# A change to a kernel

A Trainium2 kernel in raw Bass. Each change is traced through the code before it is run; then its result is given, and at the end why.

## The inputs

From the reference program:

~~~python
kernel_name = 'mk_early_fusion_d2_tok_img768_r4_703fcb'
~~~

The reference program's inputs, by name, type and shape:

~~~text
x: float32 [16, 3, 96, 96]
txt: float32 [16, 32, 192]
L0_tok_W: float32 [192, 768]
L0_attn_norm_scale: float32 [192]
L0_attn_norm_bias: float32 [192]
L0_attn_W_attn: float32 [192, 576]
L0_attn_b_attn: float32 [576]
L0_attn_W_proj: float32 [192, 192]
L0_attn_b_proj: float32 [192]
L0_attn_sinks: float32 [12]
L0_attn_rezero: float32 [1]
L0_ffn_Wr: float32 [16, 192]
L0_ffn_W1: float32 [16, 192, 768]
L0_ffn_b1: float32 [16, 768]
L0_ffn_W2: float32 [16, 768, 192]
L0_ffn_b2: float32 [16, 192]
L1_attn_qkv_weight: float32 [576, 192]
L1_attn_qkv_bias: float32 [576]
L1_attn_proj_weight: float32 [192, 192]
L1_attn_proj_bias: float32 [192]
L1_ffn_enc_w: float32 [192, 64]
L1_ffn_enc_b: float32 [64]
L1_ffn_sw_w: float32 [64, 8]
L1_ffn_sw_b: float32 [8]
L1_ffn_w1: float32 [8, 192, 64]
L1_ffn_b1: float32 [8, 64]
L1_ffn_w2: float32 [8, 64, 192]
L1_ffn_b2: float32 [8, 192]
~~~

## The kernel

This version passes the check below. Parts that the changes do not touch are left out, as marked.

~~~python
from contextlib import ExitStack
import concourse.bass as bass
from concourse import mybir
ALU = mybir.AluOpType
ACT = mybir.ActivationFunctionType
F32 = mybir.dt.float32
BF16 = mybir.dt.bfloat16
AX_X = mybir.AxisListType.X
P = 128
B = 16
NPATCH = 36
NTXT = 32
T = NPATCH + NTXT
C = 192
C1 = C - P
HEADS = 12
HD = C // HEADS
# ... lines 18 to 20 left out
PF = 6
# ... lines 22 to 27 stand in the diff
MASKED = -1.0e30
def fusion_kernel(nc, t, out):
    with ExitStack() as ctx:
        def sb(name, shape, dt=F32):
            return ctx.enter_context(nc.sbuf_tensor(name, shape, dt))
        def sem(name):
            return ctx.enter_context(nc.semaphore(name))
        bank = [ctx.enter_context(nc.psum_tensor(f"bank{i}", [P, 512], F32)) for i in range(8)]
        ident = sb("ident", [P, P])
# ... lines 37 to 42 left out
        patches = sb("patches", [P, PF, B // 2, P])
# ... lines 44 to 54 left out
        enc_w0, enc_w1 = sb("enc_w0", [P, R1]), sb("enc_w1", [C1 + 1, R1])
        sw_w = sb("sw_w", [R1 + 1, E1])
        f1_w0, f1_w1 = sb("f1_w0", [P, E1 * R1]), sb("f1_w1", [C1 + 1, E1 * R1])
# ... lines 58 to 64 stand in the diff
        mean, rstd = sb("mean", [T, B]), sb("rstd", [T, B])
        xn = sb("xn", [T, C])
        xT0, xT1 = sb("xT0", [P, T]), sb("xT1", [C1 + 1, T])
# ... lines 68 to 80 left out
        XT0, XT1 = sb("XT0", [P, B * T]), sb("XT1", [C1 + 1, B * T])
        encT = sb("encT", [R1 + 1, T])
        lg = sb("lg", [T, B, E0])
        r1, r2, r3 = (sb(f"route{i}", [T, B, E0]) for i in range(3))
        one_hot1 = sb("one_hot1", [T, B, E1])
        oneT = sb("oneT", [E1, B * T])
# ... lines 87 to 103 stand in the diff
             "filled", "patch_ps", "patch_sb", "stats_done", "sqrt_done", "ln_step", "ln_done", "xn_done", "xT_ps",
# ... lines 105 to 107 left out
        (f_xT_ps, f_xT_sb, f_hadd, f_enc_ps, f_enc_sb, f_log_ps, f_route, f_exp, gate_done,
         f_hid_ps, f_hid_sb, f_y_ps, f_acc, oneT_ps, oneT_sb, oneTc_sb, mask_ps, gm_done, yout_done) = (sem(x) for x in (
# ... lines 110 to 115 stand in the diff
            (qkv_w0[0][:, :], t["qkv0"][0:P]), (qkv_w1[0][0:C1, :], t["qkv0"][P:C]), (qkv_w1[0][C1:C1 + 1, :], t["bqkv0"]),
# ... lines 117 to 119 left out
            (mask_in[:, :], t["mask"]), (sel_in[:, :], t["sel"]),
# ... lines 121 to 127 stand in the diff
            (sw_w[0:R1, :], t["sww"]), (sw_w[R1:R1 + 1, :], t["swb"]),
# ... lines 129 to 155 stand in the diff
        @block.gpsimd
        def _(pool):
            nc.gpsimd.memset(qk[:, :, :], 0.0).then_inc(filled, 1)
            nc.gpsimd.memset(kT[:, :, :, :], 0.0).then_inc(filled, 1)
            nc.gpsimd.memset(v_all[:, :, :, :], 1.0).then_inc(filled, 1)
            nc.gpsimd.memset(xT1[:, :], 1.0).then_inc(filled, 1)
# ... lines 162 to 169 stand in the diff
                    pool.wait_ge(qkT_ps, b)
                nc.gpsimd.tensor_tensor(qk[:, :, 0:HD], rope_a[:, :, :], rope_b[:, :, :],
                                        ALU.add).then_inc(qk_done, 1)
            rope_add(0)
            with pool.Fori(1, B) as b:
                rope_add(b)
# ... lines 176 to 188 stand in the diff
                act.wait_ge(ln_step, 10 * k + 5)
                nc.scalar.activation(lnv[:, 5, :], lnv[:, 4, :], ACT.Sqrt).then_inc(sqrt_done, 1)
            def attention(l):
                base = l * B
                def evac_qk(b):
                    act.wait_ge(qkT_ps, base + b + 1)
                    act.wait_ge(s_ps, base + b)
                    nc.scalar.copy(qT[2 * SLOT:P, :, :], bank[3][2 * SLOT:P, 0:NG * T]).then_inc(q_sb, 1)
# ... lines 197 to 199 left out
                def evac_x(b):
# ... lines 201 to 207 left out
                    else:
                        nc.scalar.copy(xT0[:, :], bank[0][:, 0:T]).then_inc(xT_sb, 1)
# ... lines 210 to 246 left out
                with act.Fori(3, B) as s:
# ... lines 248 to 254 stand in the diff
            sqrt_var(1)
            def keep_x0(b):
                act.wait_ge(xT_ps, B + b + 1)
# ... lines 258 to 283 stand in the diff
            def keep_x1(b):
                act.wait_ge(xT_ps, 3 * B + b + 1)
                act.wait_ge(f_enc_ps, b)
                nc.scalar.copy(XT0[:, bass.ds(b * T, T)], bank[0][:, 0:T]).then_inc(f_xT_sb, 1)
                nc.scalar.copy(XT1[0:C1, bass.ds(b * T, T)], bank[0][0:C1, T:2 * T]).then_inc(f_xT_sb, 1)
                act.wait_ge(f_enc_ps, b + 1)
                act.wait_ge(f_log_ps, B + b)
                nc.scalar.copy(encT[0:R1, :], bank[1][0:R1, 0:T]).then_inc(f_enc_sb, 1)
# ... lines 292 to 307 stand in the diff
                nc.vector.bn_stats(stats[:, b, :], h[:, b, :]).then_inc(stats_done, 1)
            def ln(k, rows):
                dve.wait_ge(stats_done, rows)
                n = 10 * k
                add, sub, mul = ALU.add, ALU.subtract, ALU.mult
                nc.vector.tensor_tensor(lnv[:, 0, :], stats[:, :, 1], stats[:, :, 4], add).then_inc(ln_step, 1)
                nc.vector.tensor_tensor(lnv[:, 1, :], stats[:, :, 1], stats[:, :, 4], sub).then_inc(ln_step, 1)
                nc.vector.tensor_tensor(lnv[:, 3, :], stats[:, :, 2], stats[:, :, 5], add).then_inc(ln_step, 1)
# ... lines 316 to 318 left out
                nc.vector.tensor_scalar(lnv[:, 6, :], lnv[:, 3, :], 1.0 / C, EPS, mul, add).then_inc(ln_done, 1)
                dve.wait_ge(ln_done, 2 * k + 2)
                dve.wait_ge(ln_step, n + 4)
                nc.vector.tensor_tensor(lnv[:, 4, :], lnv[:, 6, :], lnv[:, 2, :], add).then_inc(ln_step, 1)
# ... lines 323 to 327 left out
                nc.vector.tensor_tensor(lnv[:, 2, :], lnv[:, 1, :], lnv[:, 5, :], add).then_inc(ln_step, 1)
# ... lines 329 to 338 left out
            def attention(l):
# ... lines 340 to 350 left out
                def row_max(b):
# ... lines 352 to 362 left out
                    for j in range(2):
                        ins = nc.vector.tensor_tensor(
# ... lines 365 to 393 left out
                def weigh(b):
# ... lines 395 to 405 left out
                    nc.vector.tensor_tensor(o[:, :, :], x[:, :, 0:HD],
                                            rden[:, :].unsqueeze(2).to_broadcast([T, HEADS, HD]),
                                            ALU.mult).then_inc(o_done, 1)
# ... lines 409 to 424 left out
                with dve.Fori(3, B - 1) as s:
                    step(s)
# ... lines 427 to 436 stand in the diff
                dve.wait_ge(patch_ps, i + 1)
# ... lines 438 to 443 left out
            attention(0)
# ... lines 445 to 460 stand in the diff
            dve.wait_ge(f_exp, 1)
            nc.vector.tensor_reduce(rs[1][:, :], r1[:, :, :], AX_X, ALU.add).then_inc(f_route, 1)
            dve.wait_ge(f_route, 3)
            nc.vector.reciprocal(rs[2][:, :], rs[1][:, :]).then_inc(f_route, 1)
# ... lines 465 to 507 stand in the diff
            normalise(0, 3 * B)
            with dve.Fori(1, B) as b:
                normalise(b, 3 * B + b)
# ... lines 511 to 547 stand in the diff
            mm = nc.tensor.matmul
            def product(dst, pairs, last):
                for i, (lhsT, rhs) in enumerate(pairs):
                    ins = mm(dst, lhsT, rhs, start=(i == 0), stop=(i == len(pairs) - 1))
                if last is not None:
                    ins.then_inc(last, 1)
            def turn_x(b, n, frees):
                pe.wait_ge(xn_done, n)
                for free, free_at in frees:
                    if not isinstance(free_at, int) or free_at > 0:
                        pe.wait_ge(free, free_at)
                nc.tensor.transpose(bank[0][:, 0:T], xn[:, 0:P], ident[0:T, 0:T])
                nc.tensor.transpose(bank[0][0:C1, T:2 * T], xn[:, P:C], ident[0:T, 0:T]).then_inc(xT_ps, 1)
            def attention(l):
                base = l * B
                def turn_qk(b):
# ... lines 564 to 569 left out
                    for g in range(2 * NG):
                        ins = nc.tensor.transpose(bank[3][:, g * T:(g + 1) * T],
# ... lines 572 to 574 left out
                def turn_p(b):
                    pe.wait_ge(e_done, base + b + 1)
                    pe.wait_ge(pT_sb, 2 * (base + b))
                    for i in range(HEADS):
                        ins = nc.tensor.transpose(bank[6 + i // 6][0:T, (i % 6) * T:(i % 6 + 1) * T], sc[:, i, :],
# ... lines 580 to 587 left out
                def scores(b):
# ... lines 589 to 592 left out
                    for g, a, z, half in parts:
                        col = (4 * g + a) * T - half * HALF
                        first = (g, a) in ((0, 0), (1, 2))
                        ins = mm(bank[4 + half][0:T, col:col + (z - a) * T], qT[:, g, :],
                                 kT[:, g, a:z, :].rearrange("p h t -> p (h t)"), start=True, stop=(l == 1),
                                 skip_group_check=True)
                        if l == 0:
                            ins = mm(bank[4 + half][0:T, col:col + (z - a) * T], ident16[:, :],
# ... lines 601 to 614 left out
                def values(b):
# ... lines 616 to 618 left out
                    for i in range(HEADS):
                        c = C + i * (HD + 1)
                        ins = mm(bank[2][0:T, c:c + HD + 1], pT[:, i, :], v_all[:, b, i, :], start=True, stop=True)
# ... lines 622 to 642 left out
                with pe.Fori(3, B) as s:
                    step(s)
# ... lines 645 to 651 stand in the diff
                product(bank[i % 2][0:100, 0:C], [(patches[:, c, i, 0:100], w_tok[:, c, :]) for c in range(PF)], patch_ps)
# ... lines 653 to 700 stand in the diff
            def route1(b):
                pe.wait_ge(f_enc_sb, b + 1)
# ... lines 703 to 718 stand in the diff
                    ins = nc.tensor.transpose(bank[g % 2][0:E1, j * T:(j + 1) * T], one_hot1[:, 4 * g + j, :], ident[0:T, 0:T])
                ins.then_inc(oneT_ps, 1)
            pe.wait_ge(oneT_sb, 4)
# ... lines 722 to 728 stand in the diff
                for c in range(RC):
                    pe.wait_ge(gm_done, g * RC + max(c - 1, 0))
                    product(bank[4 + c % 2][:, 0:G4], [(sel16[:, c, :], oneTc16[:, :])], mask_ps)
                pe.wait_ge(gm_done, (g + 1) * RC)
# ... lines 733 to 740 left out
def _layout(inputs):
# ... lines 742 to 765 left out
    ang = np.outer(np.arange(T, dtype=np.float32),
                   (1.0 / np.float32(10000.0) ** (np.arange(0, HD, 2, dtype=np.float32) / HD)).astype(np.float32))
    cos, sin = np.cos(ang).astype(np.float32), np.sin(ang).astype(np.float32)
    d["rope_c"] = f(np.repeat(cos, 2, axis=1))
# ... lines 770 to 776 stand in the diff
# ... lines 777 to 792 left out
~~~

## The check

Each version is built for the chip and then run in the instruction-level simulator with its race detector on. The run must end, and the outputs must be finite and agree with the reference within bounds. A version can fail by a data race, a semaphore race, a deadlock, NaN or inf, wrong values, a read of memory that it has not written, or a refusal by the build. The simulator fills memory that was never written with NaN and refuses most reads of bytes that still belong to an earlier tile.

## Change 1, to the kernel above

~~~diff
--- before.py
+++ after.py
@@ -22,6 +22,15 @@
 E0, F0 = 16, 768
 E1, R1 = 8, 64
 FC = F0 // P
+TOK = B * T
+TOPK = 2
+S = P
+NBLK = (TOPK * TOK + E0 * (S - 1)) // S
+NPICK = TOPK * B
+MAXB = -(-TOK // S)
+ROUND = 12582912.0
+U32 = mybir.dt.uint32
+I32 = mybir.dt.int32
 RC = E1 * R1 // P
 G4 = 4 * T
 EPS = 1e-5
@@ -58,7 +67,6 @@
         f1_w2 = sb("f1_w2", [P, RC, C])
         f1_b2 = sb("f1_b2", [E1, C])
         sel16 = sb("sel16", [E1, RC, P], BF16)
-        expert_no = sb("expert_no", [T, E0])
         h = sb("h", [T, B, C])
         stats = sb("stats", [T, B, 6])
         lnv = sb("lnv", [T, 8, B])
@@ -87,17 +95,54 @@
         oneTc = sb("oneTc", [E1, G4])
         oneTc16 = sb("oneTc16", [E1, G4], BF16)
         rs = [sb(f"rs{i}", [T, B]) for i in range(4)]
-        gate = sb("gate", [T, B, E0])
+        iota = sb("iota", [P, P])
+        tri_in = sb("tri_in", [T, T])
+        tri16, ones16 = sb("tri16", [T, T], BF16), sb("ones16", [T, T], BF16)
+        tick = sb("tick", [1, 1])
+        tok1, pad = sb("tok1", [T, 1]), sb("pad", [P, 1])
+        pad1 = sb("pad1", [P, 1])
+        pick = [sb(f"pick{k}", [T, B, E0]) for k in range(TOPK)]
+        gates = sb("gates", [T, TOPK, B])
+        picks16 = sb("picks16", [T, B, E0], BF16)
+        total, run_a, run_b = (sb(x, [T, B, E0]) for x in ("total", "run_a", "run_b"))
+        limits = sb("limits", [T, MAXB])
+        over = sb("over", [T, E0, MAXB])
+        nblk, blk_a, blk_b, first_slot = (sb(x, [T, E0]) for x in ("nblk", "blk_a", "blk_b", "first_slot"))
+        place = sb("place", [T, B, E0])
+        slot, blk_of, in_blk = (sb(x, [T, TOPK, B]) for x in ("slot", "blk_of", "in_blk"))
+        in_hot = sb("in_hot", [T, NPICK, S], BF16)
+        blk_hot = sb("blk_hot", [T, NPICK, NBLK], BF16)
+        named = sb("named", [T, NPICK, 2, NBLK], BF16)
+        passed = sb("passed", [1, NBLK, E0])
+        expert_f = sb("expert_f", [1, NBLK])
+        expert_i = sb("expert_i", [1, NBLK], I32)
+        who = sb("who", [P, 2, NBLK])
+        wt = [sb(f"wt{i}", [P, NBLK]) for i in range(4)]
+        row_in, row_out = sb("row_in", [P, NBLK], U32), sb("row_out", [P, NBLK], U32)
+        idx_in = [sb(f"idx_in{i}", [P, 1], U32) for i in range(2)]
+        idx_out = [sb(f"idx_out{i}", [P, 1], U32) for i in range(2)]
+        xg = [sb(f"xg{i}", [P, C]) for i in range(2)]
+        xs0 = [sb(f"xs0_{i}", [P, S]) for i in range(2)]
+        xs1 = [sb(f"xs1_{i}", [C1 + 1, S]) for i in range(2)]
         w1a = [sb(f"w1a{i}", [P, F0]) for i in range(2)]
         w1b = [sb(f"w1b{i}", [C1 + 1, F0]) for i in range(2)]
         w2a = [sb(f"w2a{i}", [P, FC, C]) for i in range(2)]
-        b2a = [sb(f"b2a{i}", [1, C]) for i in range(2)]
-        ones_row = sb("ones_row", [1, T])
-        hT = [sb(f"hT{i}", [P, FC, G4]) for i in range(2)]
-        gm = sb("gm", [P, RC, G4])
+        b2a = [sb(f"b2a{i}", [P, C]) for i in range(2)]
+        hb = [sb(f"hb{i}", [P, FC, S]) for i in range(2)]
+        ys = [sb(f"ys{i}", [P, C]) for i in range(2)]
+        xn_all = sb("xn_all", [T, B, C])
         yout = sb("yout", [T, B, C])
-        const_in, moe_in0, moe_in1, out_sent = (sem(x) for x in ("const_in", "moe_in0", "moe_in1", "out_sent"))
-        moe_in = [moe_in0, moe_in1]
+        yk = [yout, xn_all]
+        pixels = patches[:, :, :, :].rearrange("p c i n -> p (c i n)")
+        hid, gm = (pixels[:, i * RC * G4:(i + 1) * RC * G4].rearrange("p (c n) -> p c n", c=RC) for i in range(2))
+        const_in, ln_stored, picks_in, out_sent = (sem(x) for x in ("const_in", "ln_stored", "picks_in", "out_sent"))
+        w_in = [sem(f"w_in{i}") for i in range(2)]
+        x_in = [sem(f"x_in{i}") for i in range(2)]
+        y_out = [sem(f"y_out{i}") for i in range(2)]
+        (ln_kept, pick_done, count_ps, sort_step, who_ready, who_ps, rows_ready, idx_set, xg_ps, xs_sb, hid_ps, hid_sb, who_part,
+         blk_ps, ys_done, moe_done) = (sem(x) for x in (
+             "ln_kept", "pick_done", "count_ps", "sort_step", "who_ready", "who_ps", "rows_ready", "idx_set", "xg_ps",
+             "xs_sb", "hid_ps", "hid_sb", "who_part", "blk_ps", "ys_done", "moe_done"))
         (filled, patch_ps, patch_sb, stats_done, sqrt_done, ln_step, ln_done, xn_done, xT_ps, xT_sb, qkv_ps, v_sb,
          rope_mul, qk_done, qkT_ps, q_sb, k_sb, s_ps, top_raw, top_done, s_sub, e_done, sink_done, pT_ps, pT_sb, o_ps,
          den_done, rden_done, o_done, oT_ps, oT_sb, y_ps, h_done) = (sem(x) for x in (
@@ -110,6 +155,8 @@
              "f_xT_ps", "f_xT_sb", "f_hadd", "f_enc_ps", "f_enc_sb", "f_log_ps", "f_route", "f_exp", "gate_done",
              "f_hid_ps", "f_hid_sb", "f_y_ps", "f_acc", "oneT_ps", "oneT_sb", "oneTc_sb", "mask_ps", "gm_done",
              "yout_done"))
+        ln_rows = nc.dram_tensor("ln_rows", (TOK, C), F32, kind="Internal").ap()
+        y_rows = nc.dram_tensor("y_rows", (TOPK * TOK + S, C), F32, kind="Internal").ap()
         consts = [
             (w_tok[:, :, :], t["wtokT"]), (patches[:, :, :, :], t["patchT"]), (ident[:, :], t["ident"]),
             (h[NPATCH:T, :, :], t["txt"].rearrange("b n c -> n b c")),
@@ -121,7 +168,8 @@
             (proj_w0[0][:, :], t["proj0"][0:P]), (proj_w1[0][0:C1, :], t["proj0"][P:C]), (proj_w1[0][C1:C1 + 1, :], t["bproj0"]),
             (sinks[:, :], t["sinks"].to_broadcast([T, HEADS])), (rezero[:, :], t["rezero"].to_broadcast([T, 1])),
             (router0[:, :], t["wrT"][0:P]), (router1[:, :], t["wrT"][P:C]),
-            (expert_no[:, :], t["expert_no"].to_broadcast([T, E0])),
+            (iota[:, :], t["iota"].to_broadcast([P, P])), (tri_in[:, :], t["tri"]),
+            (tok1[:, :], t["tok1"]), (pad[:, :], t["pad"]),
             (qkv_w0[1][:, :], t["qkv1"][0:P]), (qkv_w1[1][0:C1, :], t["qkv1"][P:C]), (qkv_w1[1][C1:C1 + 1, :], t["bqkv1"]),
             (proj_w0[1][:, :], t["proj1"][0:P]), (proj_w1[1][0:C1, :], t["proj1"][P:C]), (proj_w1[1][C1:C1 + 1, :], t["bproj1"]),
             (enc_w0[:, :], t["encw"][0:P]), (enc_w1[0:C1, :], t["encw"][P:C]), (enc_w1[C1:C1 + 1, :], t["encb"]),
@@ -129,27 +177,43 @@
             (f1_w0[:, :], t["f1w1"][0:P]), (f1_w1[0:C1, :], t["f1w1"][P:C]), (f1_w1[C1:C1 + 1, :], t["f1b1"]),
             (f1_w2[:, :, :], t["f1w2"].rearrange("(c p) n -> p c n", p=P)), (f1_b2[:, :], t["f1b2"]),
         ]
+        FILLS = 10
         ALL_IN = 16 * len(consts)
+        def blk(m, k):
+            return 2 * m + k, k % 2, m + k // 2 + 1
+        def positive(x):
+            return not isinstance(x, int) or x > 0
         block = ctx.enter_context(nc.Block())
         @block.sync
         def _(sp):
             for dst, src in consts:
                 sp.dma_start(dst, src).then_inc(const_in, 16)
-            def load_expert(p, e, free):
-                if free is not None:
-                    sp.wait_ge(f_y_ps, free)
+            sp.wait_ge(ln_kept, B)
+            sp.dma_start(ln_rows.rearrange("(b t) c -> t b c", b=B), xn_all[:, :, :]).then_inc(ln_stored, 16)
+            def load_weights(m, k):
+                j, p, u = blk(m, k)
+                if positive(j - 1):
+                    sp.wait_ge(blk_ps, j - 1)
+                    sp.wait_ge(ys_done, j - 1)
+                e = sp.value_load(expert_i[0:1, bass.ds(j, 1)], min_val=0, max_val=E0 - 1)
                 w1 = t["w1"][bass.ds(e, 1), :, :].rearrange("o k f -> (o k) f")
                 w2 = t["w2"][bass.ds(e, 1), :, :].rearrange("o (c p) n -> (o p) c n", p=P)
-                sp.dma_start(w1a[p][:, :], w1[0:P]).then_inc(moe_in[p], 16)
-                sp.dma_start(w1b[p][0:C1, :], w1[P:C]).then_inc(moe_in[p], 16)
-                sp.dma_start(w1b[p][C1:C1 + 1, :], t["b1"][bass.ds(e, 1), :]).then_inc(moe_in[p], 16)
-                sp.dma_start(w2a[p][:, :, :], w2).then_inc(moe_in[p], 16)
-                sp.dma_start(b2a[p][:, :], t["b2"][bass.ds(e, 1), :]).then_inc(moe_in[p], 16)
-            load_expert(0, 0, None)
-            load_expert(1, 1, None)
-            with sp.Fori(2, E0 - 1, 2) as e:
-                for p in range(2):
-                    load_expert(p, e + p, B * (e + p - 1))
+                sp.dma_start(w1a[p][:, :], w1[0:P]).then_inc(w_in[p], 16)
+                sp.dma_start(w1b[p][0:C1, :], w1[P:C]).then_inc(w_in[p], 16)
+                sp.dma_start(w1b[p][C1:C1 + 1, :], t["b1"][bass.ds(e, 1), :]).then_inc(w_in[p], 16)
+                sp.dma_start(w2a[p][:, :, :], w2).then_inc(w_in[p], 16)
+                sp.dma_start(b2a[p][:, :], t["b2"][bass.ds(e, 1), :].to_broadcast([P, C])).then_inc(w_in[p], 16)
+            sp.wait_ge(who_ready, 1)
+            load_weights(0, 0)
+            load_weights(0, 1)
+            with sp.Fori(1, NBLK // 2) as m:
+                load_weights(m, 0)
+                load_weights(m, 1)
+            for p in range(2):
+                sp.wait_ge(y_out[p], 16 * (NBLK // 2))
+            for k in range(TOPK):
+                sp.dma_start(yk[k][:, :, :], y_rows[k * TOK:(k + 1) * TOK].rearrange("(b t) c -> t b c", b=B)) \
+                    .then_inc(picks_in, 16)
             sp.wait_ge(yout_done, B)
             sp.dma_start(out.rearrange("b n c -> n b c"), yout[:, :, :]).then_inc(out_sent, 16)
             sp.wait_ge(out_sent, 16)
@@ -162,8 +226,11 @@
             nc.gpsimd.memset(oT1[:, :], 1.0).then_inc(filled, 1)
             nc.gpsimd.memset(XT1[:, :], 1.0).then_inc(filled, 1)
             nc.gpsimd.memset(encT[:, :], 1.0).then_inc(filled, 1)
-            nc.gpsimd.memset(ones_row[:, :], 1.0).then_inc(filled, 1)
-            pool.wait_ge(filled, 8)
+            for p in range(2):
+                nc.gpsimd.memset(xs1[p][:, :], 1.0).then_inc(filled, 1)
+            nc.gpsimd.memset(ones16[:, :], 1.0).then_inc(filled, 1)
+            pool.wait_ge(filled, FILLS)
+            pool.wait_ge(const_in, ALL_IN)
             def rope_add(b):
                 pool.wait_ge(rope_mul, b + 1)
                 if not isinstance(b, int) or b:
@@ -176,13 +243,53 @@
             def add_ln(b):
                 pool.wait_ge(xn_done, B + b + 1)
                 nc.gpsimd.tensor_tensor(h[:, b, :], h[:, b, :], xn[:, :], ALU.add).then_inc(f_hadd, 1)
+                nc.gpsimd.tensor_copy(xn_all[:, b, :], xn[:, :]).then_inc(ln_kept, 1)
             with pool.Fori(0, B) as b:
                 add_ln(b)
-            with pool.Fori(0, B // 4) as g:
+            def take_waits():
+                nc.gpsimd.tensor_tensor(tick[:, :], tok1[0:1, 0:1], tok1[0:1, 0:1], ALU.add)
+            def fetch(m, k, n):
+                j, p, u = blk(m, k)
+                if positive(u - 1):
+                    pool.wait_ge(x_in[p], 16 * (u - 1))
+                    pool.wait_ge(xg_ps, j - 1)
+                pool.wait_ge(rows_ready, 1)
+                nc.gpsimd.tensor_copy(idx_in[p][:, :], row_in[:, bass.ds(j, 1)]).then_inc(idx_set, 1)
+                pool.wait_ge(idx_set, n)
+                pool.wait_ge(ln_stored, 16)
+                take_waits()
+                nc.gpsimd.indirect_dma_start(xg[p][:, :], None, ln_rows,
+                                             bass.IndirectOffsetOnAxis(idx_in[p][:, 0:1], 0)).then_inc(x_in[p], 16)
+            def store(m, k, n):
+                j, p, u = blk(m, k)
+                if positive(u - 1):
+                    pool.wait_ge(y_out[p], 16 * (u - 1))
+                pool.wait_ge(rows_ready, 1)
+                nc.gpsimd.tensor_copy(idx_out[p][:, :], row_out[:, bass.ds(j, 1)]).then_inc(idx_set, 1)
+                pool.wait_ge(idx_set, n)
+                pool.wait_ge(ys_done, j + 1)
+                take_waits()
+                nc.gpsimd.indirect_dma_start(y_rows, bass.IndirectOffsetOnAxis(idx_out[p][:, 0:1], 0), ys[p][:, :],
+                                             None).then_inc(y_out[p], 16)
+            fetch(0, 0, 1)
+            fetch(0, 1, 2)
+            for k in range(2):
+                fetch(0, k + 2, 2 * k + 3)
+                store(0, k, 2 * k + 4)
+            with pool.Fori(1, NBLK // 2 - 1) as m:
+                for k in range(2):
+                    fetch(m, k + 2, 4 * m + 2 * k + 3)
+                    store(m, k, 4 * m + 2 * k + 4)
+            for k in range(2):
+                store(NBLK // 2 - 1, k, 2 * NBLK - 1 + k)
+            def chunk_marks(g):
                 pool.wait_ge(oneT_sb, 4)
-                pool.wait_ge(f_y_ps, E0 * B + 4 * g)
+                pool.wait_ge(f_y_ps, 4 * g) if positive(g) else None
                 nc.gpsimd.tensor_copy(oneTc16[:, :], oneT[:, bass.ds(g * G4, G4)]).then_inc(oneTc_sb, 1)
                 nc.gpsimd.tensor_copy(oneTc[:, :], oneT[:, bass.ds(g * G4, G4)]).then_inc(oneTc_sb, 1)
+            chunk_marks(0)
+            with pool.Fori(1, B // 4) as g:
+                chunk_marks(g)
         @block.scalar
         def _(act):
             def sqrt_var(k):
@@ -248,7 +355,7 @@
                     step(s)
                 for s in range(B, B + 3):
                     step(s)
-            act.wait_ge(filled, 8)
+            act.wait_ge(filled, FILLS)
             act.wait_ge(const_in, ALL_IN)
             sqrt_var(0)
             attention(0)
@@ -258,26 +365,39 @@
                 act.wait_ge(f_log_ps, b)
                 nc.scalar.copy(xT0[:, :], bank[0][:, 0:T]).then_inc(f_xT_sb, 1)
                 nc.scalar.copy(xT1[0:C1, :], bank[0][0:C1, T:2 * T]).then_inc(f_xT_sb, 1)
-                nc.scalar.copy(XT0[:, bass.ds(b * T, T)], bank[0][:, 0:T]).then_inc(f_xT_sb, 1)
-                nc.scalar.copy(XT1[0:C1, bass.ds(b * T, T)], bank[0][0:C1, T:2 * T]).then_inc(f_xT_sb, 1)
             keep_x0(0)
             with act.Fori(1, B) as b:
                 keep_x0(b)
             act.wait_ge(f_route, 2)
             nc.scalar.activation(r1[:, :, :], r1[:, :, :], ACT.Exp).then_inc(f_exp, 1)
-            def gelus(e):
-                for g in range(4):
-                    for c in range(FC):
-                        act.wait_ge(f_hid_ps, (e * 4 + g) * FC + c + 1)
-                        if c == 0:
-                            if g >= 2:
-                                act.wait_ge(f_y_ps, e * B + 4 * (g - 1))
-                            else:
-                                act.wait_ge(f_y_ps, e * B)
-                        nc.scalar.activation(hT[g % 2][:, c, :], bank[c % 4][:, 0:G4], ACT.Gelu).then_inc(f_hid_sb, 1)
-            gelus(0)
-            with act.Fori(1, E0) as e:
-                gelus(e)
+            def keep_block(m, k):
+                j, p, u = blk(m, k)
+                act.wait_ge(xg_ps, j + 1)
+                if positive(j - 1):
+                    act.wait_ge(hid_ps, 2 * (j - 1))
+                nc.scalar.copy(xs0[p][:, :], bank[0][:, 0:S]).then_inc(xs_sb, 1)
+                nc.scalar.copy(xs1[p][0:C1, :], bank[0][0:C1, S:2 * S]).then_inc(xs_sb, 1)
+            def gelu_block(m, k):
+                j, p, u = blk(m, k)
+                if positive(j - 1):
+                    act.wait_ge(blk_ps, j - 1)
+                act.wait_ge(hid_ps, 2 * j + 1)
+                nc.scalar.activation(hb[p][:, 0:4, :].rearrange("p c s -> p (c s)"), bank[1 + 2 * p][:, 0:4 * S],
+                                     ACT.Gelu).then_inc(hid_sb, 1)
+                act.wait_ge(hid_ps, 2 * j + 2)
+                nc.scalar.activation(hb[p][:, 4:6, :].rearrange("p c s -> p (c s)"), bank[2 + 2 * p][:, 0:2 * S],
+                                     ACT.Gelu).then_inc(hid_sb, 1)
+            keep_block(0, 0)
+            keep_block(0, 1)
+            gelu_block(0, 0)
+            for k in range(1, 3):
+                keep_block(0, k + 1)
+                gelu_block(0, k)
+            with act.Fori(1, NBLK // 2 - 1) as m:
+                for k in range(1, 3):
+                    keep_block(m, k + 1)
+                    gelu_block(m, k)
+            gelu_block(NBLK // 2 - 1, 1)
             sqrt_var(2)
             attention(1)
             sqrt_var(3)
@@ -292,16 +412,19 @@
             keep_x1(0)
             with act.Fori(1, B) as b:
                 keep_x1(b)
-            act.wait_ge(f_route, 14)
+            act.wait_ge(f_route, 9)
             nc.scalar.activation(r1[:, :, 0:E1], r1[:, :, 0:E1], ACT.Exp).then_inc(f_exp, 1)
             for g in range(4):
                 act.wait_ge(oneT_ps, g + 1)
                 nc.scalar.copy(oneT[:, g * G4:(g + 1) * G4], bank[g % 2][0:E1, 0:G4]).then_inc(oneT_sb, 1)
-            with act.Fori(0, B // 4) as g:
-                act.wait_ge(f_y_ps, E0 * B + 4 * g)
+            def gelus(g):
+                act.wait_ge(f_y_ps, 4 * g) if positive(g) else None
                 for c in range(RC):
-                    act.wait_ge(f_hid_ps, E0 * 4 * FC + g * RC + c + 1)
-                    nc.scalar.activation(hT[0][:, c, :], bank[c][:, 0:G4], ACT.Gelu).then_inc(f_hid_sb, 1)
+                    act.wait_ge(f_hid_ps, g * RC + c + 1)
+                    nc.scalar.activation(hid[:, c, :], bank[c][:, 0:G4], ACT.Gelu).then_inc(f_hid_sb, 1)
+            gelus(0)
+            with act.Fori(1, B // 4) as g:
+                gelus(g)
         @block.vector
         def _(dve):
             def row_stats(b):
@@ -427,10 +550,11 @@
                 for s in range(B - 1, B + 3):
                     step(s)
             dve.wait_ge(const_in, ALL_IN)
-            dve.wait_ge(filled, 8)
+            dve.wait_ge(filled, FILLS)
             nc.vector.tensor_copy(ident16[:, :], ident[0:T, 0:T])
             nc.vector.tensor_copy(mask16[:, :].rearrange("p (h k) -> p h k", k=T),
                                   mask_in[:, :].unsqueeze(1).to_broadcast([T, 6, T]))
+            nc.vector.tensor_copy(tri16[:, :], tri_in[:, :])
             nc.vector.tensor_copy(sel16[:, :, :].rearrange("p c n -> p (c n)"), sel_in[:, :])
             nc.vector.tensor_scalar(sinks4[:, :], sinks[:, :], 4.0, None, ALU.mult)
             for i in range(B // 2):
@@ -445,16 +569,13 @@
             ln(1, 2 * B)
             normalise(0, B)
             with dve.Fori(1, B) as b:
+                dve.wait_ge(ln_kept, b)
                 dve.wait_ge(f_hadd, b)
                 normalise(b, B + b)
             dve.wait_ge(f_log_ps, B)
-            r = [10 * 1]
-            def seq(ins):
-                r[0] += 1
-                ins.then_inc(f_route, 1)
             bc = lambda x, n: x.unsqueeze(2).to_broadcast([T, B, n])
             logit0 = bank[2][0:T, 0:B * E0].rearrange("p (b e) -> p b e", e=E0)
-            nexp = expert_no[:, :].unsqueeze(1).to_broadcast([T, B, E0])
+            nexp = iota[0:T, 0:E0].unsqueeze(1).to_broadcast([T, B, E0])
             nc.vector.tensor_reduce(rs[0][:, :], logit0, AX_X, ALU.max).then_inc(f_route, 1)
             dve.wait_ge(f_route, 1)
             nc.vector.tensor_tensor(r1[:, :, :], logit0, bc(rs[0][:, :], E0), ALU.subtract).then_inc(f_route, 1)
@@ -465,43 +586,109 @@
             dve.wait_ge(f_route, 4)
             nc.vector.tensor_tensor(r1[:, :, :], r1[:, :, :], bc(rs[2][:, :], E0), ALU.mult).then_inc(f_route, 1)
             cnt = 5
-            for k in range(2):
-                dve.wait_ge(f_route, cnt)
-                nc.vector.tensor_reduce(rs[0][:, :], r1[:, :, :], AX_X, ALU.max).then_inc(f_route, 1)
-                dve.wait_ge(f_route, cnt + 1)
-                nc.vector.tensor_tensor(r2[:, :, :], r1[:, :, :], bc(rs[0][:, :], E0), ALU.is_lt).then_inc(gate_done, 1)
-                dve.wait_ge(gate_done, 4 * k + 1)
-                nc.vector.scalar_tensor_tensor(r3[:, :, :], r2[:, :, :], float(E0), nexp, ALU.mult, ALU.add).then_inc(gate_done, 1)
-                dve.wait_ge(gate_done, 4 * k + 2)
-                nc.vector.tensor_reduce(rs[1][:, :], r3[:, :, :], AX_X, ALU.min).then_inc(gate_done, 1)
-                dve.wait_ge(gate_done, 4 * k + 3)
-                nc.vector.tensor_tensor(r2[:, :, :], nexp, bc(rs[1][:, :], E0), ALU.is_equal).then_inc(gate_done, 1)
-                dve.wait_ge(gate_done, 4 * k + 4)
+            for k in range(TOPK):
+                best = gates[:, k, :]
+                dve.wait_ge(f_route, cnt + k)
+                nc.vector.tensor_reduce(best, r1[:, :, :], AX_X, ALU.max).then_inc(pick_done, 1)
+                dve.wait_ge(pick_done, 5 * k + 1)
+                nc.vector.tensor_tensor(r2[:, :, :], r1[:, :, :], bc(best, E0), ALU.is_lt).then_inc(pick_done, 1)
+                dve.wait_ge(pick_done, 5 * k + 2)
+                nc.vector.scalar_tensor_tensor(r3[:, :, :], r2[:, :, :], float(E0), nexp, ALU.mult, ALU.add).then_inc(pick_done, 1)
+                dve.wait_ge(pick_done, 5 * k + 3)
+                nc.vector.tensor_reduce(rs[1][:, :], r3[:, :, :], AX_X, ALU.min).then_inc(pick_done, 1)
+                dve.wait_ge(pick_done, 5 * k + 4)
+                nc.vector.tensor_tensor(pick[k][:, :, :], nexp, bc(rs[1][:, :], E0), ALU.is_equal).then_inc(pick_done, 1)
+                dve.wait_ge(pick_done, 5 * k + 5)
                 if k == 0:
-                    nc.vector.tensor_tensor(gate[:, :, :], r2[:, :, :], r1[:, :, :], ALU.mult).then_inc(f_route, 1)
-                    nc.vector.scalar_tensor_tensor(r1[:, :, :], r2[:, :, :], -2.0, r1[:, :, :], ALU.mult, ALU.add) \
+                    nc.vector.scalar_tensor_tensor(r1[:, :, :], pick[0][:, :, :], -2.0, r1[:, :, :], ALU.mult, ALU.add) \
                         .then_inc(f_route, 1)
-                    cnt = 8
-                else:
-                    nc.vector.tensor_tensor(r3[:, :, :], r2[:, :, :], r1[:, :, :], ALU.mult).then_inc(f_route, 1)
-                    dve.wait_ge(f_route, cnt + 2)
-                    nc.vector.tensor_tensor(gate[:, :, :], gate[:, :, :], r3[:, :, :], ALU.add).then_inc(f_route, 1)
-            dve.wait_ge(f_route, 11)
+            steps = [0]
+            def link(ins):
+                steps[0] += 1
+                ins.then_inc(sort_step, 1)
+                dve.wait_ge(sort_step, steps[0])
+            tt, ts, stt = nc.vector.tensor_tensor, nc.vector.tensor_scalar, nc.vector.scalar_tensor_tensor
+            tt(picks16[:, :, :], pick[0][:, :, :], pick[1][:, :, :], ALU.add).then_inc(pick_done, 1)
+            dve.wait_ge(count_ps, 1)
+            link(nc.vector.tensor_copy(total[:, :, :], bank[1][0:T, 0:B * E0].rearrange("p (b e) -> p b e", e=E0)))
+            src, dst = total, run_a
+            for d in (1, 2, 4, 8):
+                nc.vector.tensor_copy(dst[:, 0:d, :], src[:, 0:d, :]).then_inc(sort_step, 1)
+                steps[0] += 1
+                link(tt(dst[:, d:B, :], src[:, d:B, :], src[:, 0:B - d, :], ALU.add))
+                src, dst = dst, (run_b if dst is run_a else run_a)
+            running = src
+            link(ts(limits[:, :], iota[0:T, 0:MAXB], float(S), None, ALU.mult))
+            link(tt(over[:, :, :], running[:, B - 1, :].unsqueeze(2).to_broadcast([T, E0, MAXB]),
+                    limits[:, :].unsqueeze(1).to_broadcast([T, E0, MAXB]), ALU.is_gt))
+            link(nc.vector.tensor_reduce(nblk[:, :], over[:, :, :], AX_X, ALU.add))
+            src, dst = nblk, blk_a
+            for d in (1, 2, 4, 8):
+                nc.vector.tensor_copy(dst[:, 0:d], src[:, 0:d]).then_inc(sort_step, 1)
+                steps[0] += 1
+                link(tt(dst[:, d:E0], src[:, d:E0], src[:, 0:E0 - d], ALU.add))
+                src, dst = dst, (blk_b if dst is blk_a else blk_a)
+            blk_end = src
+            link(tt(passed[:, :, :], blk_end[0:1, :].unsqueeze(1).to_broadcast([1, NBLK, E0]),
+                    iota[0:1, 0:NBLK].unsqueeze(2).to_broadcast([1, NBLK, E0]), ALU.is_le))
+            link(nc.vector.tensor_reduce(expert_f[:, :], passed[:, :, :], AX_X, ALU.add))
+            ts(expert_i[:, :], expert_f[:, :], float(E0 - 1), None, ALU.min).then_inc(who_ready, 1)
+            link(tt(first_slot[:, :], blk_end[:, :], nblk[:, :], ALU.subtract))
+            link(ts(first_slot[:, :], first_slot[:, :], float(S), None, ALU.mult))
+            link(tt(place[:, :, :], bank[0][0:T, 0:B * E0].rearrange("p (b e) -> p b e", e=E0), running[:, :, :], ALU.add))
+            link(tt(place[:, :, :], place[:, :, :], total[:, :, :], ALU.subtract))
+            link(tt(place[:, :, :], place[:, :, :], first_slot[:, :].unsqueeze(1).to_broadcast([T, B, E0]), ALU.add))
+            for k in range(TOPK):
+                link(tt(r2[:, :, :], pick[k][:, :, :], place[:, :, :], ALU.mult))
+                link(nc.vector.tensor_reduce(slot[:, k, :], r2[:, :, :], AX_X, ALU.add))
+            link(ts(blk_of[:, :, :], slot[:, :, :], 1.0 / S, -(S - 1) / (2.0 * S), ALU.mult, ALU.add))
+            link(ts(blk_of[:, :, :], blk_of[:, :, :], ROUND, -ROUND, ALU.add, ALU.add))
+            link(stt(in_blk[:, :, :], blk_of[:, :, :], -float(S), slot[:, :, :], ALU.mult, ALU.add))
+            flat = lambda x, n: x[:, :, :].rearrange("p k b -> p (k b)").unsqueeze(2).to_broadcast([T, NPICK, n])
+            link(tt(blk_hot[:, :, :], flat(blk_of, NBLK), iota[0:T, 0:NBLK].unsqueeze(1).to_broadcast([T, NPICK, NBLK]),
+                    ALU.is_equal))
+            link(ts(named[:, :, 0, :], blk_hot[:, :, :], tok1[:, 0:1], None, ALU.mult))
+            link(tt(named[:, :, 1, :], blk_hot[:, :, :], iota[0:T, 0:NPICK].unsqueeze(2).to_broadcast([T, NPICK, NBLK]),
+                    ALU.mult))
+            tt(in_hot[:, :, :], flat(in_blk, S), iota[0:T, :].unsqueeze(1).to_broadcast([T, NPICK, S]),
+               ALU.is_equal).then_inc(who_ready, 1)
+            dve.wait_ge(who_ps, 1)
+            link(nc.vector.tensor_copy(who[:, :, :], bank[2][:, 0:2 * NBLK].rearrange("p (x j) -> p x j", x=2)))
+            link(stt(wt[0][:, :], who[:, 1, :], float(T), who[:, 0, :], ALU.mult, ALU.add))
+            link(ts(wt[1][:, :], wt[0][:, :], float(TOK), -float(TOK), ALU.is_gt, ALU.mult))
+            link(tt(wt[1][:, :], wt[1][:, :], wt[0][:, :], ALU.add))
+            link(ts(wt[1][:, :], wt[1][:, :], -1.0, 0.0, ALU.add, ALU.max))
+            link(nc.vector.tensor_copy(row_in[:, :], wt[1][:, :]))
+            link(ts(wt[2][:, :], who[:, 0, :], 0.0, None, ALU.is_gt))
+            link(ts(pad1[:, :], pad[:, :], 1.0, None, ALU.add))
+            link(ts(wt[3][:, :], wt[0][:, :], pad1[:, 0:1], None, ALU.subtract))
+            link(tt(wt[3][:, :], wt[3][:, :], wt[2][:, :], ALU.mult))
+            link(ts(wt[3][:, :], wt[3][:, :], pad[:, 0:1], None, ALU.add))
+            nc.vector.tensor_copy(row_out[:, :], wt[3][:, :]).then_inc(rows_ready, 1)
+            def finish_block(m, k):
+                j, p, u = blk(m, k)
+                if positive(u - 1):
+                    dve.wait_ge(y_out[p], 16 * (u - 1))
+                dve.wait_ge(w_in[p], 80 * u)
+                dve.wait_ge(blk_ps, j + 1)
+                nc.vector.tensor_tensor(ys[p][:, :], bank[5 + p][:, 0:C], b2a[p][:, :], ALU.add).then_inc(ys_done, 1)
+            finish_block(0, 0)
+            finish_block(0, 1)
+            with dve.Fori(1, NBLK // 2) as m:
+                finish_block(m, 0)
+                finish_block(m, 1)
+            dve.wait_ge(picks_in, 16 * TOPK)
             dve.wait_ge(f_hadd, B)
-            def add_expert(e):
-                for b in range(B):
-                    dve.wait_ge(f_y_ps, e * B + b + 1)
-                    if b == 0:
-                        dve.wait_ge(f_acc, e * B)
-                    nc.vector.scalar_tensor_tensor(h[:, b, :], bank[4 + b % 4][0:T, 0:C],
-                                                   gate[:, b, bass.ds(e, 1)], h[:, b, :], ALU.mult,
-                                                   ALU.add).then_inc(f_acc, 1)
-            add_expert(0)
-            with dve.Fori(1, E0) as e:
-                add_expert(e)
-            dve.wait_ge(f_acc, E0 * B)
-            for b in range(B):
+            def add_picks(b):
+                for k in range(TOPK):
+                    if k:
+                        dve.wait_ge(moe_done, 2 * b + 1)
+                    nc.vector.scalar_tensor_tensor(h[:, b, :], yk[k][:, b, :], gates[:, k, bass.ds(b, 1)], h[:, b, :],
+                                                   ALU.mult, ALU.add).then_inc(moe_done, 1)
+                dve.wait_ge(moe_done, 2 * b + 2)
                 row_stats(b)
+            with dve.Fori(0, B) as b:
+                add_picks(b)
             ln(2, 3 * B)
             attention(1)
             ln(3, 4 * B)
@@ -511,37 +698,38 @@
             dve.wait_ge(f_log_ps, 2 * B)
             logit1 = bank[2][0:T, 0:B * E1].rearrange("p (b e) -> p b e", e=E1)
             q1, q2, q3 = (x[:, :, 0:E1] for x in (r1, r2, r3))
-            nexp1 = expert_no[:, 0:E1].unsqueeze(1).to_broadcast([T, B, E1])
+            nexp1 = iota[0:T, 0:E1].unsqueeze(1).to_broadcast([T, B, E1])
             nc.vector.tensor_reduce(rs[0][:, :], logit1, AX_X, ALU.max).then_inc(f_route, 1)
-            dve.wait_ge(f_route, 12)
+            dve.wait_ge(f_route, 7)
             nc.vector.tensor_tensor(q2, logit1, bc(rs[0][:, :], E1), ALU.is_lt).then_inc(f_route, 1)
             nc.vector.tensor_tensor(q1, logit1, bc(rs[0][:, :], E1), ALU.subtract).then_inc(f_route, 1)
-            dve.wait_ge(f_route, 14)
+            dve.wait_ge(f_route, 9)
             nc.vector.scalar_tensor_tensor(q3, q2, float(E0), nexp1, ALU.mult, ALU.add).then_inc(f_route, 1)
-            dve.wait_ge(f_route, 15)
+            dve.wait_ge(f_route, 10)
             nc.vector.tensor_reduce(rs[1][:, :], q3, AX_X, ALU.min).then_inc(f_route, 1)
-            dve.wait_ge(f_route, 16)
+            dve.wait_ge(f_route, 11)
             nc.vector.tensor_tensor(one_hot1[:, :, :], nexp1, bc(rs[1][:, :], E1), ALU.is_equal).then_inc(f_route, 1)
             dve.wait_ge(f_exp, 2)
             nc.vector.tensor_reduce(rs[2][:, :], q1, AX_X, ALU.add).then_inc(f_route, 1)
-            dve.wait_ge(f_route, 18)
+            dve.wait_ge(f_route, 13)
             nc.vector.reciprocal(rs[3][:, :], rs[2][:, :]).then_inc(f_route, 1)
-            dve.wait_ge(f_route, 19)
+            dve.wait_ge(f_route, 14)
             def weighted(g):
                 for c in range(RC):
-                    dve.wait_ge(f_hid_sb, E0 * 4 * FC + g * RC + c + 1)
+                    dve.wait_ge(f_hid_sb, g * RC + c + 1)
                     dve.wait_ge(mask_ps, g * RC + c + 1)
-                    if c == 0:
-                        dve.wait_ge(f_y_ps, E0 * B + 4 * g)
-                    nc.vector.tensor_tensor(gm[:, c, :], hT[0][:, c, :], bank[4 + c % 2][:, 0:G4],
+                    if c == 0 and positive(g):
+                        dve.wait_ge(f_y_ps, 4 * g)
+                    nc.vector.tensor_tensor(gm[:, c, :], hid[:, c, :], bank[4 + c % 2][:, 0:G4],
                                             ALU.mult).then_inc(gm_done, 1)
                 for j in range(4):
-                    dve.wait_ge(f_y_ps, E0 * B + 4 * g + j + 1)
+                    dve.wait_ge(f_y_ps, 4 * g + j + 1)
                     b = 4 * g + j
                     nc.vector.scalar_tensor_tensor(yout[:, b, :], bank[6 + j % 2][0:T, 0:C],
                                                    rs[3][:, bass.ds(b, 1)], h[:, b, :], ALU.mult,
                                                    ALU.add).then_inc(yout_done, 1)
-            with dve.Fori(0, B // 4) as g:
+            weighted(0)
+            with dve.Fori(1, B // 4) as g:
                 weighted(g)
         @block.tensor
         def _(pe):
@@ -645,7 +833,7 @@
                 for s in range(B, B + 3):
                     step(s)
             pe.wait_ge(const_in, ALL_IN)
-            pe.wait_ge(filled, 8)
+            pe.wait_ge(filled, FILLS)
             for i in range(B // 2):
                 if i >= 2:
                     pe.wait_ge(patch_sb, i - 1)
@@ -653,48 +841,69 @@
             pe.wait_ge(patch_sb, B // 2)
             attention(0)
             def route0(b):
-                pe.wait_ge(f_xT_sb, 4 * (b + 1))
+                pe.wait_ge(f_xT_sb, 2 * (b + 1))
                 product(bank[2][0:T, bass.ds(b * E0, E0)], [(xT0[:, :], router0[:, :]), (xT1[0:C1, :], router1[:, :])], f_log_ps)
             turn_x(0, B + 1, [(h_done, B)])
             with pe.Fori(1, B) as b:
                 route0(b - 1)
-                turn_x(b, B + b + 1, [(f_xT_sb, 4 * b)])
+                turn_x(b, B + b + 1, [(f_xT_sb, 2 * b)])
             route0(B - 1)
-            pe.wait_ge(f_xT_sb, 4 * B)
-            pe.wait_ge(f_route, 2)
-            def hidden(p, e, g):
+            pe.wait_ge(pick_done, 11)
+            pe.wait_ge(f_xT_sb, 2 * B)
+            picks = picks16[:, :, :].rearrange("p b e -> p (b e)")
+            product(bank[0][0:T, 0:B * E0], [(tri16[:, :], picks)], None)
+            product(bank[1][0:T, 0:B * E0], [(ones16[:, :], picks)], count_ps)
+            pe.wait_ge(who_ready, 2)
+            names = named[:, :, :, :].rearrange("p i x j -> p i (x j)")
+            mm(bank[2][:, 0:2 * NBLK], in_hot[:, 0, :], names[:, 0, :], start=True, stop=False, skip_group_check=True)
+            with pe.Fori(1, NPICK) as i:
+                mm(bank[2][:, 0:2 * NBLK], in_hot[:, bass.ds(i, 1), :].rearrange("p o s -> p (o s)"),
+                   names[:, bass.ds(i, 1), :].rearrange("p o s -> p (o s)"), start=False, stop=True,
+                   skip_group_check=True).then_inc(who_part, 1)
+            pe.wait_ge(who_part, NPICK - 1)
+            pe.nop().then_inc(who_ps, 1)
+            def turn_block(m, k):
+                j, p, u = blk(m, k)
+                pe.wait_ge(x_in[p], 16 * u)
+                if positive(j):
+                    pe.wait_ge(xs_sb, 2 * j)
+                nc.tensor.transpose(bank[0][:, 0:S], xg[p][:, 0:P], ident[:, :])
+                nc.tensor.transpose(bank[0][0:C1, S:2 * S], xg[p][:, P:C], ident[:, :]).then_inc(xg_ps, 1)
+            def hidden_block(m, k):
+                j, p, u = blk(m, k)
+                pe.wait_ge(w_in[p], 80 * u)
+                pe.wait_ge(xs_sb, 2 * j + 2)
+                if positive(j - 1):
+                    pe.wait_ge(hid_sb, 2 * (j - 1))
                 for c in range(FC):
-                    n = (e * 4 + g) * FC + c
-                    back = 3 if c >= 4 else 1 if c < 2 else 5
-                    if not isinstance(n, int) or n >= FC or c >= 4:
-                        pe.wait_ge(f_hid_sb, n - back)
-                    cols = slice(g * G4, (g + 1) * G4)
-                    product(bank[c % 4][:, 0:G4], [(w1a[p][:, c * P:(c + 1) * P], XT0[:, cols]),
-                                                   (w1b[p][:, c * P:(c + 1) * P], XT1[:, cols])], f_hid_ps)
-            def down(p, e, g):
-                pe.wait_ge(f_hid_sb, (e * 4 + g + 1) * FC)
-                for j in range(4):
-                    if not (isinstance(e, int) and e == 0 and g == 0):
-                        pe.wait_ge(f_acc, e * B + 4 * (g - 1) + j + 1)
-                    product(bank[4 + j][0:T, 0:C],
-                            [(hT[g % 2][:, c, j * T:(j + 1) * T], w2a[p][:, c, :]) for c in range(FC)]
-                            + [(ones_row[:, :], b2a[p][:, :])], f_y_ps)
-            def expert(p, e, n):
-                pe.wait_ge(moe_in[p], n)
-                hidden(p, e, 0)
-                for g in range(1, 4):
-                    hidden(p, e, g)
-                    down(p, e, g - 1)
-                down(p, e, 3)
-            expert(0, 0, 80)
-            expert(1, 1, 80)
-            with pe.Fori(2, E0 - 1, 2) as e:
-                for p in range(2):
-                    expert(p, e + p, 40 * (e + 2))
-            pe.wait_ge(f_acc, E0 * B)
+                    cols = slice(c * P, (c + 1) * P)
+                    product(bank[1 + 2 * p + c // 4][:, (c % 4) * S:(c % 4 + 1) * S],
+                            [(w1a[p][:, cols], xs0[p][:, :]), (w1b[p][:, cols], xs1[p][:, :])],
+                            hid_ps if c in (3, FC - 1) else None)
+            def down_block(m, k):
+                j, p, u = blk(m, k)
+                pe.wait_ge(hid_sb, 2 * j + 2)
+                if positive(j - 1):
+                    pe.wait_ge(ys_done, j - 1)
+                product(bank[5 + p][:, 0:C], [(hb[p][:, c, :], w2a[p][:, c, :]) for c in range(FC)], blk_ps)
+            turn_block(0, 0)
+            turn_block(0, 1)
+            hidden_block(0, 0)
+            for k in range(1, 3):
+                turn_block(0, k + 1)
+                hidden_block(0, k)
+                down_block(0, k - 1)
+            with pe.Fori(1, NBLK // 2 - 1) as m:
+                for k in range(1, 3):
+                    turn_block(m, k + 1)
+                    hidden_block(m, k)
+                    down_block(m, k - 1)
+            hidden_block(NBLK // 2 - 1, 1)
+            down_block(NBLK // 2 - 1, 0)
+            down_block(NBLK // 2 - 1, 1)
             attention(1)
             def encode(b):
-                pe.wait_ge(f_xT_sb, 4 * B + 2 * (b + 1))
+                pe.wait_ge(f_xT_sb, 2 * B + 2 * (b + 1))
                 pe.wait_ge(f_enc_sb, b) if not isinstance(b, int) or b else None
                 cols = bass.ds(b * T, T)
                 product(bank[1][0:R1, 0:T], [(enc_w0[:, :], XT0[:, cols]), (enc_w1[:, :], XT1[:, cols])], f_enc_ps)
@@ -703,16 +912,16 @@
                 product(bank[2][0:T, bass.ds(b * E1, E1)], [(encT[:, :], sw_w[:, :])], f_log_ps)
             turn_x(0, 3 * B + 1, [(h_done, 2 * B)])
             encode(0)
-            turn_x(1, 3 * B + 2, [(f_xT_sb, 4 * B + 2)])
+            turn_x(1, 3 * B + 2, [(f_xT_sb, 2 * B + 2)])
             route1(0)
             with pe.Fori(2, B) as b:
                 encode(b - 1)
-                turn_x(b, 3 * B + b + 1, [(f_xT_sb, 4 * B + 2 * b)])
+                turn_x(b, 3 * B + b + 1, [(f_xT_sb, 2 * B + 2 * b)])
                 route1(b - 1)
             encode(B - 1)
             route1(B - 1)
             for g in range(4):
-                pe.wait_ge(f_route, 17)
+                pe.wait_ge(f_route, 12)
                 if g >= 2:
                     pe.wait_ge(oneT_sb, g - 1)
                 for j in range(4):
@@ -722,7 +931,7 @@
             def dense(g):
                 cols = bass.ds(g * G4, G4)
                 for c in range(RC):
-                    pe.wait_ge(f_hid_sb, E0 * 4 * FC + g * RC)
+                    pe.wait_ge(f_hid_sb, g * RC)
                     product(bank[c][:, 0:G4], [(f1_w0[:, c * P:(c + 1) * P], XT0[:, cols]),
                                                (f1_w1[:, c * P:(c + 1) * P], XT1[:, cols])], f_hid_ps)
                 pe.wait_ge(oneTc_sb, 2 * (g + 1))
@@ -770,7 +979,10 @@
     d["rope_s"] = f(np.stack([-sin, sin], axis=-1).reshape(T, HD))
     d["ident"] = np.eye(P, dtype=np.float32)
     d["mask"] = np.triu(np.full((T, T), MASKED, np.float32), 1)
-    d["expert_no"] = np.arange(E0, dtype=np.float32).reshape(1, -1)
+    d["iota"] = np.arange(P, dtype=np.float32).reshape(1, -1)
+    d["tri"] = np.triu(np.ones((T, T), np.float32), 1)
+    d["tok1"] = np.arange(1, T + 1, dtype=np.float32).reshape(-1, 1)
+    d["pad"] = (TOPK * TOK + np.arange(P, dtype=np.float32)).reshape(-1, 1)
     sel = np.zeros((E1, RC * P), np.float32)
     for e in range(E1):
         sel[e, e * R1:(e + 1) * R1] = 1.0
~~~

### Trace

1. Hunks in order.
- Constants: TOK=1088, NBLK=(2176+16·127)//128=32, NPICK=32, MAXB=9.
- Buffers: `expert_no`, `gate`, `hT`, `ones_row` and old `gm` go; sort tables, `xg`, `xs0/xs1`, `hb`, `ys`, `xn_all` come; `hid`/`gm` alias `patches`; `yk` aliases `yout`, `xn_all`.
- Semaphores: `moe_in` replaced by `w_in`, `x_in`, `y_out` and counters. DRAM: `ln_rows`, `y_rows`.
- SP: stores LN rows, loads weights per block, reloads picks.
- Pool: fills, `ln_kept`, gathers and scatters, `chunk_marks`.
- ACT: `keep_x0` shortened, block evacuations, final gelus renumbered.
- DVE: picks, sort, `finish_block`, `add_picks`, renumbered `f_route`.
- PE: counts into banks 0 and 1, names into bank 2, block matmuls in banks 0 to 6.
- Host: `iota`, `tri`, `tok1`, `pad`.

2. Fills. Printed memsets are qk, kT, v_all, xT1, oT1, XT1, encT (7), two xs1, ones16: 10, equal to `FILLS = 10`. `ones_row` had been the eighth. Every waiter uses FILLS.

3. Router counters. `f_route` runs 1, 2 (exp), 3, 4, 5; the k=0 subtraction makes 6, and k=1 waits `cnt + k` = 6. The second router gives 7, then 8 and 9 (ACT waits 9), 10, 11, 12 (PE waits 12), 13, 14. `pick_done` is 1-5, 6-10, then 11 with `picks16`; PE waits 11. Consistent. `f_xT_sb` now rises 2 per batch: route0 waits 2(b+1), turn_x 2b, later offset 2B. XT0 is still written by `keep_x1` before `encode`.

4. Does the second gate survive the -2 update? `gates[:, 1]` is the maximum of untouched probabilities, since pick 0 became negative. Ties resolve to the lowest index through the min over `r3`.

5. Sort arithmetic. `tri` is 1 for k<m, so bank 0 holds strictly earlier tokens; ones16 gives totals. Scan d=1,2,4,8 alternates total→run_a→run_b→run_a→run_b; `total` and `nblk` stay intact. Each copy adds to `steps[0]`, so the following link waits both. Limits are 0..1024 and `is_gt` counts ceil(n/128). The expert of block j is the count of `blk_end <= j`, clamped to 15. The worst case of 32 blocks equals NBLK.
Slot 127: 0.992-0.496 rounds to 0; slot 128: 1-0.496=0.504 rounds to 1; slot 0 rounds to 0. The Trainium skill gives VectorE FP32 compute, so ROUND works.

6. Names. `tok1` up to 68 and pick number up to 31 are exact in bf16. wt0 = 68i+t+1, from 1 to 2176. row_in subtracts 1088 only when above 1088 and ends in 0..1087; padding gives max(-1,0)=0. row_out is wt0-1 for real slots, 2176+p for padding; `y_rows` has 2304 rows. In bounds. Rows 0..2175 are each written exactly once, so the read-back meets no unwritten row.

7. Accumulation in bank 2. First matmul start=True, then 31 with start=False over the same 64 columns; nothing else starts in that bank meanwhile. Is the `pe.nop()` increment a completion signal? The PSUM page warns that a nop increment may fire early, but `pe.wait_ge(who_part, NPICK - 1)` stands before it, each increment sits on a matmul, and matmuls complete in order. Closed. The logits in bank 2 were read before `pick_done` 11.

8. Pool run by hand. `idx_set`: fetch 1, 2; then 3 (fetch 2), 4 (store 0), 5, 6; m=1 gives 7..10; m=14 ends at 62; the last stores are 63, 64. fetch(2) has u=2, waits x_in[0]≥16 and xg_ps≥1. store(2) waits y_out[0]≥16 and ys_done≥3. Index RAW on Pool is held by `idx_set`. `tick` is rewritten, but the copy between two ticks is waited for, and its completion comes after each core's earlier share.

9. Weights. load(2) waits blk_ps 1 and ys_done 1: block 0 has finished with w1a, w2a and b2a. Round u reaches 80u; the next round's increments come after the previous total was consumed. `value_load` reads `expert_i` after who_ready 1. Block 31 has u=16, p=1.

10. PE and ACT. PE: turn 0,1, hid 0, turn 2, hid 1, down 0, turn 3, hid 2, down 1; m=14 ends turn 31, hid 30, down 29; then hid 31, down 30, down 31. ACT: keep 0,1, gelu 0, keep 2, gelu 1 and so on, last gelu 31. turn(j) waits xs_sb 2j; keep(j) waits hid_ps 2(j-1), freeing xs of j-2; hidden(j) waits hid_sb 2(j-1); gelu(j) waits blk_ps j-1; down(j) waits ys_done j-1.
Is there a cycle? store(0) needs down 0, which needs turn 2, whose fetch precedes store(0). hid 2 needs load 2, which needs down 0, earlier on PE. load 3 needs down 1, after hid 2. No cycle.

11. Banks. Hidden uses 1,2 for p=0 and 3,4 for p=1; four chunks of 128 fp32 fill one bank exactly. Each chunk's start clears only bits of finished groups. hid 0 overwrites bank 2 only after x_in, which needs rows_ready, after DVE copied `who`. Bank 0: DVE's `place` read precedes who_ready 2, which PE awaits. Outputs use 5 and 6. ACT and PE are never together in one bank.

12. Scatter into `y_rows`. Are store(j) and store(j+1) ordered? store(j+1) waits y_out of its own parity and ys_done, not the other y_out. Real rows differ. Padding slots in both blocks name the same row 2176+p, so two DMAs in flight may write the same DRAM bytes; the DMA page says the same queue does not order them. The values are never read. Partial and wholly empty tail blocks make such an overlap likely. Whether the detector resolves indirect destinations is not printed; this remains a real open risk, without effect on values.

13. Aliases. SP reloads xn_all only after y_out reaches 256 on both, which follows ln_stored. yout is read in add_picks and rewritten later on DVE. `hid`/`gm` take 2176 of 6144 fp32 of patches, long after the patch products. In the last phase weighted(0) and gelus(0) drop only waits at zero; f_hid_sb and f_y_ps now start at zero because their expert users are gone. Lines 733-740 are left out and not judged.

14. add_picks: f_hadd B and picks_in 32 precede; moe_done 2b+1, 2b+2 order the chain on h and the statistics. xn is protected by `ln_kept, b` and `f_hadd, b`.

15. Operand rules. Pool touches no PSUM; `finish_block` has one PSUM input; 4-byte PSUM outputs; indices are U32. SBUF grows by about 50 KiB and loses about 18 KiB; the total cannot be formed from printed lines.

16. Weighing: counters, banks, arithmetic and order of engines agree throughout. The riskiest access is the scatter's shared padding rows, possible as a data race report; no wait closes it, only the fact that nobody reads them. The riskiest closed access is the PE overwrite of bank 2, closed by `pe.wait_ge(x_in[p], 16 * u)` behind `rows_ready`. The forecast is a pass, with a data race as the second possibility.

Verdict before the run: it passes the check (chance of passing: 64 in 100).

### Result

The version failed with a data race.

~~~text
RaceCondition: Single-core race (core 0)
WRITE(y_rows) without proper synchronization with prior op WRITE(y_rows) that updates y_out1 to 240, but this WRITE only waited on y_out1 >= 224. Both are SDMA packets (numbered per (queue, engine) ring, over the whole run, in the order their producers registered them): prior is packet #61 on SWDGE queue 0 (qPoolDynamic) engine 0; current is packet #62 on SWDGE queue 0 (qPoolDynamic) engine 0: same ring (engine 0), but no packet from #61 up to (not including) #62 carries DMB or WB, and a bit on the later packet itself orders nothing before it. Remedy: DMB or WB on the earlier packet (or one be [cut]
Prior Instruction I-431 :  PL DMACopy out=[dt.float32@y_rows_set:[[192, 2304], [1, 192]]] in=[dt.float32@ys1_set:[[192, 128], [1, 192]], dt.uint32@idx_out1_set:[[1, 128], [1, 1]], R[Pool_last_index_429]] queue=qPoolDynamic mode=Copy oob_is_err=True cce_op=AluOpType.bypass single_packet=False ant_dge_precooked=False  update:S[y_out1]+=16
Current Instruction I-442 :  PL DMACopy out=[dt.float32@y_rows_set:[[192, 2304], [1, 192]]] in=[dt.float32@ys0_set:[[192, 128], [1, 192]], dt.uint32@idx_out0_set:[[1, 128], [1, 1]], R[Pool_last_index_440]] queue=qPoolDynamic mode=Copy oob_is_err=True cce_op=AluOpType.bypass single_packet=False ant_dge_precooked=False  update:S[y_out0]+=16
~~~

## Trying a fix

Step 12 found it: I-431 is block 29's scatter, raising y_out1 to 240; I-442 is block 30's, whose only y_out1 wait is the 224 inherited from block 29. Each `store` must await its predecessor's other-parity count, 16 * (m + k).

~~~diff
--- before.py
+++ after.py
@@ -269,4 +269,6 @@
                 pool.wait_ge(idx_set, n)
                 pool.wait_ge(ys_done, j + 1)
+                if positive(m + k):
+                    pool.wait_ge(y_out[1 - p], 16 * (m + k))
                 take_waits()
                 nc.gpsimd.indirect_dma_start(y_rows, bass.IndirectOffsetOnAxis(idx_out[p][:, 0:1], 0), ys[p][:, :],
~~~

For k=0 the new wait asks y_out[1] for 16*m; for k=1 it asks y_out[0] for 16*(m + 1). Block 30 thus waits for 240, so scatters land one after another. Each awaited scatter was issued earlier on Pool, so no cycle arises, and no buffer is added. What remains is a fault after block 30, in the read-back, second attention or dense phase, where some lines are left out; their printed counters agree. Chance of passing: 85 in 100.

The patched version passed the check.

The pass confirms that the added waits close the reported race; the patched version was not run on a chip. The patch cures it by real completion order. "Each `store` must await its predecessor's other-parity count" asks too much: only stores 30 and 31 lack an order behind their predecessors. For j from 1 to 29, store j waits for `ys_done` j + 1, so for down j. PE runs down j after turn j + 2, which waits for gather j + 2, and Pool issued that gather after store j - 1. The gather's full count comes from all 16 engines by strongly ordered writes, each behind that engine's earlier writes, so store j - 1 has landed. No gather follows store 29, so this chain ends there. Separate padding rows for blocks 29, 30 and 31, through `pad` and a larger `y_rows`, are another place to mend.

## Why change 1 failed

The deciding rule, from the message and the Trainium skill's page "DMA: Bandwidth & Descriptors": one queue or ring does not order two writes. The two are ordered once the second waits for the first DMA's full completion count, or for the full count of a later DMA on the same queue whose strongly ordered increments come from every engine that the first one used. Before the change there was no scatter: DVE added every expert's result to `h` in SBUF.

On a chip the order would be just as open, but the read-back takes `y_rows[k * TOK:(k + 1) * TOK]`, ending at row 2175. The contested bytes are never read, so only the checker objects (not run on a chip).

The trace in hindsight. Step 16 went wrong. Step 12 had the fault: "Padding slots in both blocks name the same row 2176+p, so two DMAs in flight may write the same DRAM bytes". It put the risk on every neighbouring pair, and so missed that the gathers order stores 0 to 29; the order is open from store 29 to 30 and from 30 to 31. Step 16 then wrote "no wait closes it, only the fact that nobody reads them" and forecast a pass. The check lists a data race as a failure in its own right, whatever the values, so unread bytes are no defence.

The printed code showed it before the run: `pool.wait_ge(y_out[p], 16 * (u - 1))` waits on the store's own parity alone, and after the loop store 29 is followed directly by store 30, with no `fetch` between. The patched version adds the wait on the other parity.

The deciding numbers of steps 2, 5, 8 and 15 hold on a recount: 10 fills, 32 blocks, `idx_set` up to 64, about 49 KiB added and 18 KiB removed. The run of the patched version showed no second fault.

To carry over. When blocks scatter through alternating buffers with one semaphore per buffer, check whether padding entries of neighbouring blocks share a dump row: two unordered writes there are a race for the checker even if nothing reads the row. Look also at the stores after the loop, where the gathers that ordered the earlier ones have stopped.
